# A change to a kernel

A Trainium2 kernel in Tile for eight cores. Each change is traced through the code before it is run; then its result is given, and at the end why.

## The inputs

From the reference program:

~~~python
kernel_name = 'mk_audio_tower_d1_tok_aud1d512_r4_2ed2b3'
~~~

The reference program's inputs, by name, type and shape, before any split over the cores:

~~~text
x: bfloat16 [64, 5000]
L0_tok_weight: bfloat16 [16, 5000, 128]
L0_tok_bias: bfloat16 [16, 128]
L0_tok_mask: bfloat16 [5000, 128]
L0_attn_W_dq: bfloat16 [128, 64]
L0_attn_W_uq: bfloat16 [64, 128]
L0_attn_W_qr: bfloat16 [64, 16]
L0_attn_W_dkv: bfloat16 [128, 85]
L0_attn_W_ukv: bfloat16 [85, 256]
L0_attn_W_kr: bfloat16 [128, 16]
L0_attn_W_o: bfloat16 [128, 128]
L0_attn_q_ln_g: bfloat16 [64]
L0_attn_q_ln_b: bfloat16 [64]
L0_attn_kv_ln_g: bfloat16 [85]
L0_attn_kv_ln_b: bfloat16 [85]
L0_ffn_gate_w: bfloat16 [64, 128]
L0_ffn_w1: bfloat16 [64, 128, 64]
L0_ffn_w3: bfloat16 [64, 128, 64]
L0_ffn_w2: bfloat16 [64, 64, 128]
L0_ffn_sw1: bfloat16 [128, 128]
L0_ffn_sw3: bfloat16 [128, 128]
L0_ffn_sw2: bfloat16 [128, 128]
~~~

## The kernel

This version passes the check below.

~~~python
import contextlib
import ml_dtypes
import numpy as np
from concourse import mybir, bass
A = ("core_a", "core_b", "hbm")
BF = mybir.dt.bfloat16
F32 = mybir.dt.float32
I32 = mybir.dt.int32
OP = mybir.AluOpType
ACT = mybir.ActivationFunctionType
AX = mybir.AxisListType
NEG = -1e30
SC = 1.0 / np.sqrt(18.0)
def input_shard_spec():
    return {
        "x": (None, A),
        "L0_tok_weight": (None, A, None),
        "L0_tok_mask": (A, None),
        "L0_ffn_w1": (A, None, None),
        "L0_ffn_w3": (A, None, None),
        "L0_ffn_w2": (A, None, None),
    }
def _tables():
    t = np.arange(128)
    pos = t % 16
    q = t[:, None] % 32
    k = np.arange(32)[None, :]
    allowed = (q // 16 == k // 16) & (k <= q)
    mb = np.where(allowed, 0.0, NEG).astype(np.float32)
    ut = (t[:, None] < t[None, :]).astype(np.float32)
    bt = np.concatenate([mb, mb, ut], 1)
    qt = np.ones((128, 128), np.float32)
    for p in range(128):
        c = p % 32
        if c in (16, 17):
            qt[p] = np.cos(pos)
        elif c in (18, 19):
            qt[p] = np.sin(pos)
    ft = np.concatenate([qt, np.cos(pos)[:, None], np.sin(pos)[:, None]], 1)
    place = np.zeros((32, 384), np.float32)
    for h in range(8):
        for c in range(2):
            place[2 * h + c, 32 * h + 16 + c] = 1.0
            place[16 + 2 * h + c, 32 * h + 18 + c] = 1.0
    low = np.zeros((8, 8 * 128), np.float32)
    for r in range(8):
        low[:r, r * 128:(r + 1) * 128] = 1.0
    b = ml_dtypes.bfloat16
    return bt.astype(b), ft.astype(np.float32), place.astype(b), low.astype(b)
def kernel(tc, ins, outs):
    nc = tc.nc
    out = outs[0]
    W = ins["L0_tok_weight"]
    bt_np, ft_np, place_np, low_np = _tables()
    bt_d = nc.inline_tensor(bt_np)
    ft_d = nc.inline_tensor(ft_np)
    place_d = nc.inline_tensor(place_np)
    low_d = nc.inline_tensor(low_np)
    pid = nc.sync.partition_id()
    ET = mybir.EngineType
    CH = [2, 3, 3, 2, 2, 1, 1, 1, 1]
    with tc.sbuf_pool(name="sb", bufs=1) as sb, \
         tc.psum_pool(name="psh", bufs=1) as psh, \
         tc.psum_pool(name="psm", bufs=2) as psm, \
         contextlib.ExitStack() as psd_open, \
         tc.manual_schedule(engines={ET.PE, ET.Activation, ET.DVE, ET.SP, ET.Pool}):
        psd = psd_open.enter_context(tc.psum_pool(name="psd", bufs=1))
        def T(shape, dt, name):
            return sb.tile(shape, dt, name=name)
        def misc(dt=F32):
            t = psm.tile([128, 512], F32, name="m")
            return t[:] if dt == F32 else t[:].bitcast(BF)
        dummy = psd.tile([128, 512], F32, name="dummy")
        h_ps = psh.tile([128, 512], F32, name="h")
        h = h_ps[:, 0:128]
        hm = h_ps[:, 0:129]
        zt = T([128, 128], BF, "zt")
        nc.vector.memset(zt[:], 0.0)
        def warm(n, cols=128):
            r = zt[:] if cols == 128 else zt[:].unsqueeze(1).broadcast_to([128, cols // 128, 128])
            for _ in range(n):
                nc.tensor.matmul(dummy[:, 0:cols], lhsT=zt[:], rhs=r, start=True, stop=True, skip_group_check=True)
        ident = T([128, 128], BF, "ident")
        nc.gpsimd.memset(ident[:], 1.0)
        nc.gpsimd.affine_select(ident[:], ident[:], pattern=[[-1, 128]], compare_op=OP.is_equal,
                                fill=0.0, base=0, channel_multiplier=1)
        ident = ident[:]
        xs = T([64, 625], BF, "xs")
        mk = T([125, 640], BF, "mk")
        nc.scalar.preload_act_table_set("natural_log_exp_and_others")
        wt = []
        e0 = 0
        for c, n in enumerate(CH):
            w = T([125, n, 640], BF, "w%d" % c)
            src = W[e0:e0 + n].rearrange("e (p j) d -> p e (j d)", p=125)
            nc.sync.dma_start(out=w[:], in_=src)
            wt.append(w)
            e0 += n
            if c == 0:
                nc.sync.dma_start(out=mk[:], in_=ins["L0_tok_mask"].rearrange("(p j) d -> p (j d)", p=125))
                nc.sync.dma_start(out=xs[:], in_=ins["x"][:, :])
        wraw = T([128, 213], BF, "wraw")
        kr = T([128, 16], BF, "kr")
        ukv = T([85, 256], BF, "ukv")
        uq = T([64, 128], BF, "uq")
        qr = T([64, 16], BF, "qr")
        wo = T([128, 128], BF, "wo")
        gw = T([64, 128], BF, "gw")
        bias = T([128, 128], BF, "bias")
        gbq = T([64, 2], BF, "gbq")
        gbk = T([117, 2], BF, "gbk")
        sw1 = T([128, 128], BF, "sw1")
        sw3 = T([128, 128], BF, "sw3")
        sw2 = T([128, 128], BF, "sw2")
        bt = T([128, 192], BF, "bt")
        ft = T([128, 130], F32, "ft")
        inv = T([128, 2], F32, "inv")
        wkr = T([117, 384], BF, "wkr")
        low = T([128, 128], BF, "low")
        call = T([128, 128], BF, "call")
        slm = T([128, 128], BF, "slm")
        sgs = T([128, 128], BF, "sgs")
        shift = T([128, 128], BF, "shift")
        zq = T([128, 65], BF, "zq")
        zk = T([128, 118], BF, "zk")
        vv = T([128, 8, 17], BF, "vv")
        GT = T([128, 128], BF, "GT")
        ones = T([128, 128], BF, "ones")
        eps = T([128, 1], F32, "eps")
        wqr = T([64, 8, 32], BF, "wqr")
        aq = T([64, 65], BF, "aq")
        ak = T([117, 118], BF, "ak")
        gbf = T([117, 4], F32, "gbf")
        pq = nc.gpsimd
        pq.memset(bias[:], 0.0)
        pq.dma_start(out=bias[0:16, :], in_=ins["L0_tok_bias"][:, :])
        pq.memset(gbk[:, 0:1], 1.0)
        pq.memset(gbk[:, 1:2], 0.0)
        pq.memset(shift[:], 1.0)
        pq.affine_select(shift[:], shift[:], pattern=[[-1, 128]], compare_op=OP.is_equal,
                         fill=0.0, base=1, channel_multiplier=1)
        pq.memset(zq[:, 0:1], 1.0)
        pq.memset(zk[:, 0:1], 1.0)
        pq.memset(vv[:, :, 16:17], 1.0)
        pq.memset(GT[:], 0.0)
        pq.memset(ones[:], 1.0)
        pq.memset(low[:], 0.0)
        pq.memset(call[:], 0.0)
        pq.memset(slm[:], 0.0)
        pq.memset(sgs[:], 0.0)
        pq.memset(eps[:], 1e-5)
        pq.memset(inv[:, 0:1], 1.0 / 64)
        pq.memset(inv[:, 1:2], 1.0 / 85)
        pq.memset(wqr[:], 0.0)
        pq.memset(wkr[0:85, :], 0.0)
        bias8 = T([128, 128], BF, "bias8")
        pq.tensor_scalar(bias8[:], bias[:], 0.125, None, op0=OP.mult)
        pq.dma_start(out=gbq[:, 0:1], in_=ins["L0_attn_q_ln_g"].rearrange("(p o) -> p o", o=1))
        pq.dma_start(out=gbq[:, 1:2], in_=ins["L0_attn_q_ln_b"].rearrange("(p o) -> p o", o=1))
        pq.dma_start(out=gbk[0:85, 0:1], in_=ins["L0_attn_kv_ln_g"].rearrange("(p o) -> p o", o=1))
        pq.dma_start(out=gbk[0:85, 1:2], in_=ins["L0_attn_kv_ln_b"].rearrange("(p o) -> p o", o=1))
        pq.dma_start(out=kr[:], in_=ins["L0_attn_W_kr"][:, :])
        pq.dma_start(out=qr[:], in_=ins["L0_attn_W_qr"][:, :])
        pq.dma_start(out=wkr[85:117, :], in_=place_d[:, :])
        pq.dma_start(out=wo[:], in_=ins["L0_attn_W_o"][:, :])
        dq = nc.sync
        dq.dma_start(out=wraw[:, 0:64], in_=ins["L0_attn_W_dq"][:, :])
        dq.dma_start(out=wraw[:, 64:149], in_=ins["L0_attn_W_dkv"][:, :])
        dq.dma_start(out=ukv[:], in_=ins["L0_attn_W_ukv"][:, :])
        dq.dma_start(out=uq[:], in_=ins["L0_attn_W_uq"][:, :])
        w1s = T([128, 8, 64], BF, "w1s")
        w3s = T([128, 8, 64], BF, "w3s")
        w2s = T([128, 2, 256], BF, "w2s")
        dq.dma_start(out=gw[:], in_=ins["L0_ffn_gate_w"][:, :])
        dq.dma_start(out=bt[:], in_=bt_d[:, :])
        dq.dma_start(out=w1s[:], in_=ins["L0_ffn_w1"].rearrange("e d h -> d e h"))
        dq.dma_start(out=ft[:], in_=ft_d[:, :])
        dq.dma_start(out=low[0:8, :], in_=low_d[:, bass.ds(pid * 128, 128)])
        mb2 = bt[:, 0:64]
        ut = bt[:, 64:192]
        qtab = ft[:, 0:128]
        cent = T([128, 129], BF, "cent")
        nc.vector.tensor_scalar(cent[:, 0:128], ident, -1.0 / 128, None, op0=OP.add)
        nc.vector.memset(cent[:, 128:129], 1.0 / 128)
        warm(5, 512)
        xT = T([125, 5, 64], BF, "xT")
        xtp = misc(BF)
        for j in range(5):
            nc.tensor.transpose(xtp[0:125, 64 * j:64 * j + 64], xs[:, j:j + 621:5], ident[0:64, 0:64])
        nc.scalar.copy(xT[:].rearrange("p a b -> p (a b)"), xtp[0:125, 0:320])
        mine = T([128, 64, 16], BF, "mine")
        esel = T([128, 64, 32], BF, "esel")
        krp = kr[:].rearrange("p (h c) -> p h c", c=2)
        def pairs(lo):
            return wraw[:, lo:lo + 16].rearrange("p (h c) -> p h c", c=2)
        e0 = 0
        with tc.psum_pool(name="psw", bufs=4) as psw:
            for c, n in enumerate(CH):
                nc.vector.tensor_tensor(wt[c][:], wt[c][:], mk[:].unsqueeze(1).broadcast_to([125, n, 640]), op=OP.mult)
                acc = psw.tile([128, 512], F32, name="acc")
                for i in range(n):
                    nc.tensor.matmul(acc[:, 64 * i:64 * i + 64], lhsT=bias8[:], rhs=ident[:, e0 + i:e0 + i + 1].broadcast_to([128, 64]),
                                     start=True, stop=False, skip_group_check=True)
                    for j in range(5):
                        nc.tensor.matmul(acc[:, 64 * i:64 * i + 64], lhsT=wt[c][:, i, 128 * j:128 * j + 128], rhs=xT[:, j, :],
                                         start=False, stop=(j == 4), skip_group_check=True)
                warm(2 * n if c < len(CH) - 2 else 0)
                nc.scalar.copy(mine[:, :, e0:e0 + n], acc[:, 0:64 * n].rearrange("p (e b) -> p b e", e=n))
                e0 += n
                if c == 1:
                    nc.scalar.mul(esel[:, 0:32, :], ident[:, 0:32].unsqueeze(2).broadcast_to([128, 32, 32]), 2.5)
                if c == 3:
                    nc.scalar.mul(esel[:, 32:64, :], ident[:, 32:64].unsqueeze(2).broadcast_to([128, 32, 32]), 2.5)
        every = T([128, 8, 128], BF, "every")
        w1 = T([128, 8, 512], BF, "w1")
        w3 = T([128, 8, 512], BF, "w3")
        w2 = T([128, 8, 512], BF, "w2")
        with tc.collective(replica_groups=[list(range(8))], shared_outs=[every[:], w1[:], w3[:], w2[:]], sems=4) as cc:
            recv = cc.sems[0]
            inc = cc.remote_dma_broadcast_einops(every[:], mine[:].rearrange("p b e -> p (b e)"), remote_sem=recv,
                                                 rearrange="R p (S f) -> S p R f")
            nc.gpsimd.tensor_copy(w3s[0:1, 0, 0:1], mine[0:1, 0, 15:16])
            nc.sync.dma_start(out=w3s[:], in_=ins["L0_ffn_w3"].rearrange("e d h -> d e h"))
            nc.sync.dma_start(out=w2s[:], in_=ins["L0_ffn_w2"].rearrange("e (h j) d -> (e h) (j d)", j=2).rearrange("(g p) f -> p g f", p=128))
            for k, t in ((1, sw1), (3, sw3), (2, sw2)):
                nc.sync.dma_start(out=t[:], in_=ins["L0_ffn_sw%d" % k][:, :])
            cc.wait_inc(recv, inc, acquire=[every[:]])
            for k, (src, dst) in enumerate(((w1s, w1), (w3s, w3), (w2s, w2))):
                inc = cc.remote_dma_broadcast_einops(dst[:], src[:].rearrange("p a b -> p (a b)"), remote_sem=cc.sems[1 + k],
                                                     repeat="R p f -> S p R f")
            for k, dst in enumerate((w1, w3, w2)):
                cc.wait_inc(cc.sems[1 + k], inc, acquire=[dst[:]])
        nc.vector.tensor_copy(wraw[:, 149:165], kr[:])
        nc.vector.tensor_copy(pairs(165)[:, :, 0:1], krp[:, :, 1:2])
        nc.vector.tensor_scalar(pairs(165)[:, :, 1:2], krp[:, :, 0:1], -1.0, None, op0=OP.mult)
        nc.vector.tensor_scalar(pairs(181)[:, :, 0:1], krp[:, :, 1:2], -1.0, None, op0=OP.mult)
        nc.vector.tensor_copy(pairs(181)[:, :, 1:2], krp[:, :, 0:1])
        nc.vector.tensor_copy(wraw[:, 197:213], kr[:])
        wpp = misc()
        nc.tensor.matmul(wpp[:, 0:213], lhsT=cent[:, 0:128], rhs=wraw[:], start=True, stop=True)
        warm(18)
        nc.scalar.copy(gbf[:, 2:4], gbk[:])
        nc.scalar.mul(gbf[0:64, 0:1], gbq[:, 0:1], float(8.0 * SC))
        nc.scalar.copy(wkr[0:85, 0:256].rearrange("p (h c) -> p h c", c=32)[:, :, 0:16],
                       ukv[:, 0:128].rearrange("p (h c) -> p h c", c=16))
        nc.scalar.activation(ak[:], shift[0:117, 0:118], ACT.Copy, scale=gbf[:, 2:3])
        nc.scalar.copy(wkr[0:85, 256:384], ukv[:, 128:256])
        nc.scalar.copy(ak[:, 0:1], gbk[:, 1:2])
        nc.scalar.activation(aq[:], shift[0:64, 0:65], ACT.Copy, scale=gbf[0:64, 0:1])
        nc.scalar.mul(aq[:, 0:1], gbq[:, 1:2], float(SC))
        wp = T([128, 213], BF, "wp")
        rs = T([128, 2], F32, "rs")
        nc.vector.reduce_sum(rs[:, 0:1], wpp[:, 0:64], axis=AX.X)
        nc.vector.reduce_sum(rs[:, 1:2], wpp[:, 64:149], axis=AX.X)
        nc.vector.tensor_copy(wp[:, 149:213], wpp[:, 149:213])
        nc.vector.tensor_tensor(rs[:], rs[:], inv[:], op=OP.mult)
        nc.vector.tensor_copy(wqr[:, :, 0:16], uq[:].rearrange("p (h c) -> p h c", c=16))
        nc.vector.tensor_scalar(wp[:, 0:64], wpp[:, 0:64], rs[:, 0:1], 0.125, op0=OP.subtract, op1=OP.mult)
        nc.vector.tensor_scalar(wp[:, 64:149], wpp[:, 64:149], rs[:, 1:2], float(1 / np.sqrt(85.0)), op0=OP.subtract, op1=OP.mult)
        qr3 = qr[:].rearrange("p (h c) -> p h c", c=2)
        nc.vector.tensor_copy(wqr[:, :, 16:18], qr3)
        nc.vector.tensor_copy(wqr[:, :, 18:20], qr3)
        wkp = misc()
        nc.tensor.matmul(wkp[0:118, 0:384], lhsT=ak[:], rhs=wkr[:], start=True, stop=True)
        wk = T([118, 384], BF, "wk")
        nc.scalar.copy(wk[:], wkp[0:118, 0:384])
        htp = misc()
        for r in range(8):
            nc.tensor.matmul(htp[:, 0:128], lhsT=ident, rhs=every[:, r, :], start=(r == 0), stop=(r == 7))
        hT = T([128, 128], BF, "hT")
        nc.vector.tensor_copy(hT[:], htp[:, 0:128])
        for r in range(8):
            nc.tensor.matmul(hm, lhsT=every[:, r, :], rhs=cent[:], start=(r == 0), stop=False, skip_group_check=True)
        with tc.psum_pool(name="psu", bufs=1) as psu:
            upq_t = psu.tile([128, 512], F32, name="upq")
            upk_t = psu.tile([128, 512], F32, name="upk")
            upq = upq_t[:, 0:64]
            upk = upk_t[:, 0:149]
            nc.tensor.matmul(upq, lhsT=hT[:], rhs=wp[:, 0:64], start=True, stop=True)
            nc.tensor.matmul(upk, lhsT=hT[:], rhs=wp[:, 64:213], start=True, stop=True)
            wqp = misc()
            nc.tensor.matmul(wqp[0:65, 0:256], lhsT=aq[:], rhs=wqr[:].rearrange("p h c -> p (h c)"), start=True, stop=True)
            wq = T([65, 256], BF, "wq")
            warm(19)
            ss = T([128, 3], F32, "ss")
            ssh = T([128, 1], F32, "ssh")
            e1 = T([128, 1], F32, "e1")
            rr = T([128, 3], F32, "rr")
            t1 = T([128, 32], F32, "t1")
            xr = T([128, 32], F32, "xr")
            jk = T([128, 128], BF, "jk")
            nc.scalar.activation(jk[:], h, ACT.Square, accum_out=ssh[:])
            nc.scalar.activation(jk[:, 0:64], upq, ACT.Square, accum_out=ss[:, 0:1])
            nc.scalar.activation(jk[:, 0:85], upk[:, 0:85], ACT.Square, accum_out=ss[:, 1:2])
            nc.vector.tensor_scalar(e1[:], ssh[:], 1e-5 / 128, 1e-10, op0=OP.mult, op1=OP.add)
            nc.vector.tensor_scalar(ss[:, 2:3], ssh[:], (1 - 1e-5) / 128, 1e-5 * (1 - 1e-5), op0=OP.mult, op1=OP.add)
            nc.scalar.activation(rr[:], ss[:], ACT.Ln, bias=e1[:])
            nc.scalar.activation(rr[:], rr[:], ACT.Exp, scale=-0.5)
            nc.vector.tensor_copy(wq[:], wqp[0:65, 0:256])
            nc.vector.tensor_scalar(t1[:], upk[:, 85:117], ft[:, 128:129], None, op0=OP.mult)
            nc.vector.scalar_tensor_tensor(xr[:], upk[:, 117:149], ft[:, 129:130], t1[:], op0=OP.mult, op1=OP.add)
            nc.vector.tensor_scalar(zk[:, 1:86], upk[:, 0:85], rr[:, 1:2], float(np.sqrt(85.0)), op0=OP.mult, op1=OP.mult)
            nc.scalar.activation(zq[:, 1:65], upq, ACT.Copy, scale=rr[:, 0:1])
            nc.vector.tensor_scalar(zk[:, 86:118], xr[:], rr[:, 2:3], None, op0=OP.mult)
        ztk = misc(BF)
        ztq = misc(BF)
        nc.tensor.transpose(ztq[0:65, 0:128], zq[:], ident)
        nc.tensor.transpose(ztk[0:118, 0:128], zk[:], ident)
        warm(3)
        zqT = T([65, 128], BF, "zqT")
        zkT = T([118, 128], BF, "zkT")
        nc.vector.tensor_copy(zkT[:], ztk[0:118, 0:128])
        nc.scalar.copy(zqT[:], ztq[0:65, 0:128])
        qT = T([128, 2, 128], BF, "qT")
        kT = T([128, 2, 128], BF, "kT")
        with tc.psum_pool(name="pss", bufs=1) as pss:
            sc = pss.tile([128, 4, 512], F32, name="sc")
            for hp in range(4):
                nc.tensor.matmul(sc[:, hp, 0:64], lhsT=ident, rhs=mb2, start=True, stop=False, skip_group_check=True)
            kp = misc()
            qp = misc()
            for g in range(2):
                nc.tensor.matmul(qp[:, 128 * g:128 * g + 128], lhsT=wq[:, 128 * g:128 * g + 128], rhs=zqT[:], start=True, stop=True)
            for g in range(2):
                nc.tensor.matmul(kp[:, 128 * g:128 * g + 128], lhsT=wk[:, 128 * g:128 * g + 128], rhs=zkT[:], start=True, stop=True)
            vp = dummy[:, 256:384]
            nc.tensor.matmul(vp, lhsT=zkT[:], rhs=wk[:, 256:384], start=True, stop=True, skip_group_check=True)
            warm(5)
            nc.vector.tensor_tensor(qT[:], qp[:, 0:256].rearrange("p (g t) -> p g t", g=2),
                                    qtab.unsqueeze(1).broadcast_to([128, 2, 128]), op=OP.mult)
            nc.scalar.copy(kT[:].rearrange("p g t -> p (g t)"), kp[:, 0:256])
            for hg in range(2):
                for g in range(4):
                    for hp in range(4):
                        nc.tensor.matmul(sc[32 * g:32 * g + 32, hp, 32 * hg:32 * hg + 32],
                                         lhsT=qT[32 * hp:32 * hp + 32, hg, 32 * g:32 * g + 32],
                                         rhs=kT[32 * hp:32 * hp + 32, hg, 32 * g:32 * g + 32],
                                         start=False, stop=True, skip_group_check=True)
            nc.scalar.copy(vv[:, :, 0:16], vp.rearrange("p (h c) -> p h c", c=16))
            tp = misc()
            nc.tensor.matmul(tp[:, 0:129], lhsT=wo[:], rhs=cent[:], start=True, stop=True)
            nc.tensor.transpose(tp.bitcast(BF)[:, 512:576], gw[:], ident[0:64, 0:64])
            wog = T([128, 193], BF, "wog")
            woT = wog[:, 0:129]
            gT = wog[:, 129:193]
            nc.scalar.copy(wog[:, 0:129], tp[:, 0:129])
            nc.scalar.copy(wog[:, 129:193], tp.bitcast(BF)[:, 512:576])
            mx = T([128, 4, 2], F32, "mx")
            sh = T([128, 4, 2, 32], F32, "sh")
            pe = T([128, 2, 128], BF, "pe")
            pT = T([128, 2, 128], BF, "pT")
            s4 = sc[:, :, 0:64].rearrange("p a (b k) -> p a b k", b=2)
            nc.vector.reduce_max(mx[:], s4, axis=AX.X)
            for k in range(2):
                hs = slice(2 * k, 2 * k + 2)
                nc.vector.tensor_tensor(sh[:, hs], s4[:, hs], mx[:, hs].unsqueeze(3).broadcast_to([128, 2, 2, 32]), op=OP.subtract)
                nc.scalar.activation(pe[:, k, :], sh[:, hs].rearrange("p a b k -> p (a b k)"), ACT.Exp)
            for k in range(2):
                nc.vector.transpose(pT[:, k, :], pe[:, k, :])
            warm(17)
        op_ = misc()
        o3 = op_[:, 0:136].rearrange("p (h c) -> p h c", c=17)
        for hp in range(4):
            for hg in range(2):
                hh = 4 * hg + hp
                for g in range(4):
                    nc.tensor.matmul(o3[32 * g:32 * g + 32, hh, :],
                                     lhsT=pT[32 * g:32 * g + 32, hp // 2, ((hp % 2) * 2 + hg) * 32:((hp % 2) * 2 + hg) * 32 + 32],
                                     rhs=vv[32 * g:32 * g + 32, hh, :], start=True, stop=True)
        warm(8)
        rec = T([128, 8, 1], F32, "rec")
        nc.vector.reciprocal(rec[:], o3[:, :, 16:17])
        ob = T([128, 8, 16], BF, "ob")
        nc.vector.tensor_tensor(ob[:], o3[:, :, 0:16], rec[:].broadcast_to([128, 8, 16]), op=OP.mult)
        otp = misc(BF)
        nc.tensor.transpose(otp[:, 0:128], ob[:].rearrange("p h c -> p (h c)"), ident)
        warm(3)
        oT = T([128, 128], BF, "oT")
        nc.vector.tensor_copy(oT[:], otp[:, 0:128])
        nc.tensor.matmul(hm, lhsT=oT[:], rhs=woT, start=False, stop=False, skip_group_check=True)
        warm(18)
        ssq2 = T([128, 1], F32, "ssq2")
        r2 = T([128, 1], F32, "r2")
        hc = T([128, 128], BF, "hc")
        nc.scalar.activation(jk[:], h, ACT.Square, accum_out=ssq2[:])
        nc.scalar.activation(r2[:], ssq2[:], ACT.Ln, bias=eps[:], scale=1.0 / 128)
        nc.scalar.activation(r2[:], r2[:], ACT.Exp, scale=-0.5)
        nc.scalar.preload_act_table_set("silu_and_others")
        nc.vector.tensor_copy(hc[:], h)
        mcol = T([128, 1], F32, "mcol")
        nc.vector.tensor_copy(mcol[:], h_ps[:, 128:129])
        dg = T([128, 128], BF, "dg")
        nc.vector.tensor_scalar(dg[:], ident, r2[:, 0:1], None, op0=OP.mult)
        xtp2 = misc()
        nc.tensor.matmul(xtp2[:, 0:128], lhsT=hc[:], rhs=dg[:], start=True, stop=True)
        warm(4)
        x2T = T([128, 128], BF, "x2T")
        nc.vector.tensor_copy(x2T[:], xtp2[:, 0:128])
        lg = misc()
        nc.tensor.matmul(lg[:, 0:64], lhsT=x2T[:], rhs=gT, start=True, stop=True)
        m8 = T([128, 8], F32, "m8")
        th = T([128, 64], F32, "th")
        sg = T([128, 64], F32, "sg")
        sel = T([128, 64], F32, "sel")
        gs = T([128, 1], F32, "gs")
        cnt = T([128, 64], BF, "cnt")
        sgT = T([64, 128], BF, "sgT")
        tv = T([128, 33, 128], BF, "tv")
        gb = T([128, 16, 128], BF, "gb")
        psd_open.close()
        with tc.psum_pool(name="psf", bufs=2) as psf, tc.psum_pool(name="psg", bufs=3) as psg:
            w1f = w1[:].rearrange("d r f -> d (r f)")
            w3f = w3[:].rearrange("d r f -> d (r f)")
            a_ps, c_ps, s_sb, c_in = {}, {}, {}, {}
            def wcol(w, q, i):
                g = 2 * q + i // 2
                return w[:, 256 * g + i % 2:256 * g + 256:2]
            def cols(q):
                return 128 if q == 8 else 512
            def tvq(q):
                return tv[:, 4 * q:4 * q + cols(q) // 128, :].rearrange("p a b -> p (a b)")
            def up(q, ps, pool, name, w, sw):
                ps[q] = pool.tile([128, 512], F32, name=name)
                for i in range(cols(q) // 128):
                    nc.tensor.matmul(ps[q][:, 128 * i:128 * i + 128], lhsT=sw[:] if q == 8 else wcol(w, q, i),
                                     rhs=x2T[:], start=True, stop=True)
            def PA(q):
                up(q, a_ps, psf, "a", w1f, sw1)
            def PC(q):
                up(q, c_ps, psg, "c", w3f, sw3)
                c_in[q] = c_ps[q]
            def S(q):
                s_sb[q] = T([128, 512], BF, "s%d" % q)
                nc.scalar.activation(s_sb[q][:, 0:cols(q)], a_ps[q][:, 0:cols(q)], ACT.Silu)
            def CE(q):
                c_in[q] = T([128, 512], BF, "c%d" % q)
                nc.scalar.copy(c_in[q][:], c_ps[q][:])
            def M(q, eng=nc.vector):
                eng.tensor_tensor(tvq(q), s_sb[q][:, 0:cols(q)], c_in[q][:, 0:cols(q)], op=OP.mult)
            g_ps = {}
            def GP(b):
                g_ps[b] = misc()
                for i in range(4):
                    g = 4 * b + i
                    nc.tensor.matmul(g_ps[b][:, 128 * i:128 * i + 128],
                                     lhsT=esel[:, 4 * g:4 * g + 4, :].rearrange("p e h -> p (e h)"),
                                     rhs=GT[:], start=True, stop=True)
            def GE(b):
                nc.scalar.copy(gb[:, 4 * b:4 * b + 4, :].rearrange("p a b -> p (a b)"), g_ps[b])
            def GM(q, eng, lo=0, hi=2):
                tq = tv[:, 4 * q + 2 * lo:4 * q + 2 * hi, :].rearrange("p (a j) t -> p a j t", j=2)
                eng.tensor_tensor(tq, tq, gb[:, 2 * q + lo:2 * q + hi, :].unsqueeze(2).broadcast_to([128, hi - lo, 2, 128]), op=OP.mult)
            def D(q, tiles=range(4), last=False):
                for i in tiles:
                    g = 2 * q + i // 2
                    nc.tensor.matmul(h, lhsT=tv[:, 4 * q + i, :], rhs=w2[:, g // 2, 256 * (g % 2) + 128 * (i % 2):256 * (g % 2) + 128 * (i % 2) + 128],
                                     start=False, stop=(last and i == tiles[-1]), skip_group_check=True)
            V, P = nc.vector, nc.gpsimd
            nc.scalar.activation(th[:], lg[:, 0:64], ACT.Tanh, scale=0.5)
            nc.vector.max(m8[:], lg[:, 0:64])
            PA(8)
            PC(8)
            PA(0)
            PC(0)
            PA(1)
            S(8)
            S(0)
            nc.vector.tensor_scalar(sg[:], th[:], 0.5, 0.5, op0=OP.mult, op1=OP.add)
            nc.vector.tensor_scalar(slm[:, 0:64], lg[:, 0:64], m8[:, 1:2], None, op0=OP.is_ge)
            M(8)
            nc.vector.tensor_tensor_reduce(out=sel[:], in0=sg[:], in1=slm[:, 0:64], scale=1.0, scalar=1e-20,
                                           op0=OP.mult, op1=OP.add, accum_out=gs[:])
            cp = misc()
            nc.tensor.matmul(cp[:, 0:64], lhsT=ones[:], rhs=slm[:, 0:64], start=True, stop=True)
            nc.scalar.copy(cnt[:], cp[:, 0:64])
            with tc.collective(replica_groups=[list(range(8))], shared_outs=[call[0:8, 0:64]], sems=1) as cc:
                (recv,) = cc.sems
                inc = cc.remote_dma_broadcast_einops(call[0:8, 0:64], cnt[0:1, :], remote_sem=recv, repeat="R p f -> S (R p) f")
                S(1)
                nc.vector.reciprocal(gs[:], gs[:])
                M(0)
                nc.vector.tensor_scalar(sgs[:, 0:64], sel[:], gs[:, 0:1], None, op0=OP.mult)
                PC(1)
                PA(2)
                S(2)
                M(1)
                PC(2)
                PA(3)
                S(3)
                pp = misc()
                nc.tensor.matmul(pp[:, 0:128], lhsT=slm[:], rhs=ut, start=True, stop=False)
                gtp = misc(BF)
                nc.tensor.transpose(gtp[:, 0:128], sgs[:], ident)
                PC(3)
                CE(3)
                M(3, P)
                nc.vector.tensor_copy(sgT[:], gtp[0:64, 0:128])
                M(2)
                PA(4)
                S(4)
                cc.wait_inc(recv, inc, acquire=[call[0:8, 0:64]])
            nc.tensor.matmul(h, lhsT=tv[:, 32, :], rhs=sw2[:], start=False, stop=False, skip_group_check=True)
            PC(4)
            nc.tensor.matmul(pp[:, 0:128], lhsT=call[:], rhs=low[:], start=False, stop=True)
            nc.vector.scalar_tensor_tensor(GT[0:64, :], pp[0:64, 0:128], 256.0, sgT[:], op0=OP.is_lt, op1=OP.mult)
            PA(5)
            S(5)
            GP(0)
            GE(0)
            PC(5)
            M(4)
            GP(1)
            GE(1)
            M(5)
            PA(6)
            S(6)
            GM(0, V)
            GM(1, P)
            PC(6)
            GP(2)
            GE(2)
            GM(2, V)
            GM(3, P)
            M(6)
            PA(7)
            S(7)
            PC(7)
            GP(3)
            GE(3)
            D(0)
            D(2)
            D(1)
            GM(4, V)
            GM(5, P)
            M(7)
            D(4)
            D(3)
            GM(6, V)
            GM(7, V)
            D(6)
            D(7)
            D(5, last=True)
        ho = T([128, 128], BF, "ho")
        nc.vector.tensor_scalar(ho[:], h, mcol[:, 0:1], None, op0=OP.add)
        fin = [T([64, 1024], BF, "fin%d" % k) for k in range(2)]
        o4 = out[:, :, :].rearrange("b e p -> (b e p)").rearrange("(r k a f) -> k r a f", r=8, k=2, a=8)
        with tc.collective(replica_groups=[list(range(8))], shared_outs=[f[:] for f in fin], sems=2) as cc:
            for k in range(2):
                inc = cc.remote_dma_broadcast_einops(fin[k][:], ho[64 * k:64 * k + 64, :], remote_sem=cc.sems[k],
                                                     repeat="R (a b) c -> S (R a) (b c)", sizes={"b": 8})
            for k in range(2):
                cc.wait_inc(cc.sems[k], inc, acquire=[fin[k][:]])
        for k in range(2):
            nc.sync.dma_start(out=o4[k], in_=fin[k][:])
~~~

## The check

Each version is built for the chip and then run in the instruction-level simulator with its race detector on. The run must end, and the outputs must be finite and agree with the reference within bounds. A version can fail by a data race, a semaphore race, a deadlock, NaN or inf, wrong values, a read of memory that it has not written, or a refusal by the build. The simulator fills memory that was never written with NaN and refuses most reads of bytes that still belong to an earlier tile. Tile gives a tile its slot at its first write; tiles of one tag take their slots in the order in which the code first writes them, while other ready work may be reordered; a deadlock over slots is found when the kernel is built.

## Change 1, to the kernel above

~~~diff
--- before.py
+++ after.py
@@ -87,7 +87,7 @@
         ident = ident[:]
         xs = T([64, 625], BF, "xs")
         mk = T([125, 640], BF, "mk")
-        nc.scalar.preload_act_table_set("natural_log_exp_and_others")
+        nc.scalar.preload_act_table_set("abs_reciprocal_sqrt_and_small")
         wt = []
         e0 = 0
         for c, n in enumerate(CH):
@@ -294,13 +294,13 @@
             nc.scalar.activation(jk[:, 0:85], upk[:, 0:85], ACT.Square, accum_out=ss[:, 1:2])
             nc.vector.tensor_scalar(e1[:], ssh[:], 1e-5 / 128, 1e-10, op0=OP.mult, op1=OP.add)
             nc.vector.tensor_scalar(ss[:, 2:3], ssh[:], (1 - 1e-5) / 128, 1e-5 * (1 - 1e-5), op0=OP.mult, op1=OP.add)
-            nc.scalar.activation(rr[:], ss[:], ACT.Ln, bias=e1[:])
-            nc.scalar.activation(rr[:], rr[:], ACT.Exp, scale=-0.5)
+            nc.scalar.activation(rr[:], ss[:], ACT.Abs_reciprocal_sqrt, bias=e1[:])
             nc.vector.tensor_copy(wq[:], wqp[0:65, 0:256])
             nc.vector.tensor_scalar(t1[:], upk[:, 85:117], ft[:, 128:129], None, op0=OP.mult)
             nc.vector.scalar_tensor_tensor(xr[:], upk[:, 117:149], ft[:, 129:130], t1[:], op0=OP.mult, op1=OP.add)
             nc.vector.tensor_scalar(zk[:, 1:86], upk[:, 0:85], rr[:, 1:2], float(np.sqrt(85.0)), op0=OP.mult, op1=OP.mult)
             nc.scalar.activation(zq[:, 1:65], upq, ACT.Copy, scale=rr[:, 0:1])
+            nc.scalar.preload_act_table_set("exp_and_others")
             nc.vector.tensor_scalar(zk[:, 86:118], xr[:], rr[:, 2:3], None, op0=OP.mult)
         ztk = misc(BF)
         ztq = misc(BF)
@@ -309,8 +309,8 @@
         warm(3)
         zqT = T([65, 128], BF, "zqT")
         zkT = T([118, 128], BF, "zkT")
+        nc.vector.tensor_copy(zqT[:], ztq[0:65, 0:128])
         nc.vector.tensor_copy(zkT[:], ztk[0:118, 0:128])
-        nc.scalar.copy(zqT[:], ztq[0:65, 0:128])
         qT = T([128, 2, 128], BF, "qT")
         kT = T([128, 2, 128], BF, "kT")
         with tc.psum_pool(name="pss", bufs=1) as pss:
@@ -355,6 +355,7 @@
                 hs = slice(2 * k, 2 * k + 2)
                 nc.vector.tensor_tensor(sh[:, hs], s4[:, hs], mx[:, hs].unsqueeze(3).broadcast_to([128, 2, 2, 32]), op=OP.subtract)
                 nc.scalar.activation(pe[:, k, :], sh[:, hs].rearrange("p a b k -> p (a b k)"), ACT.Exp)
+            nc.scalar.preload_act_table_set("abs_reciprocal_sqrt_and_small")
             for k in range(2):
                 nc.vector.transpose(pT[:, k, :], pe[:, k, :])
             warm(17)
@@ -369,9 +370,8 @@
                                      rhs=vv[32 * g:32 * g + 32, hh, :], start=True, stop=True)
         warm(8)
         rec = T([128, 8, 1], F32, "rec")
-        nc.vector.reciprocal(rec[:], o3[:, :, 16:17])
         ob = T([128, 8, 16], BF, "ob")
-        nc.vector.tensor_tensor(ob[:], o3[:, :, 0:16], rec[:].broadcast_to([128, 8, 16]), op=OP.mult)
+        nc.vector.tensor_tensor(ob[:], o3[:, :, 0:16], o3[:, :, 16:17].broadcast_to([128, 8, 16]), op=OP.divide)
         otp = misc(BF)
         nc.tensor.transpose(otp[:, 0:128], ob[:].rearrange("p h c -> p (h c)"), ident)
         warm(3)
@@ -383,8 +383,7 @@
         r2 = T([128, 1], F32, "r2")
         hc = T([128, 128], BF, "hc")
         nc.scalar.activation(jk[:], h, ACT.Square, accum_out=ssq2[:])
-        nc.scalar.activation(r2[:], ssq2[:], ACT.Ln, bias=eps[:], scale=1.0 / 128)
-        nc.scalar.activation(r2[:], r2[:], ACT.Exp, scale=-0.5)
+        nc.scalar.activation(r2[:], ssq2[:], ACT.Abs_reciprocal_sqrt, bias=eps[:], scale=1.0 / 128)
         nc.scalar.preload_act_table_set("silu_and_others")
         nc.vector.tensor_copy(hc[:], h)
         mcol = T([128, 1], F32, "mcol")
@@ -429,14 +428,17 @@
             def PC(q):
                 up(q, c_ps, psg, "c", w3f, sw3)
                 c_in[q] = c_ps[q]
-            def S(q):
-                s_sb[q] = T([128, 512], BF, "s%d" % q)
-                nc.scalar.activation(s_sb[q][:, 0:cols(q)], a_ps[q][:, 0:cols(q)], ACT.Silu)
+            def S(q, lo=0, hi=None):
+                hi = hi or cols(q)
+                if lo == 0:
+                    s_sb[q] = T([128, 512], BF, "s%d" % q)
+                nc.scalar.activation(s_sb[q][:, lo:hi], a_ps[q][:, lo:hi], ACT.Silu)
             def CE(q):
                 c_in[q] = T([128, 512], BF, "c%d" % q)
                 nc.scalar.copy(c_in[q][:], c_ps[q][:])
-            def M(q, eng=nc.vector):
-                eng.tensor_tensor(tvq(q), s_sb[q][:, 0:cols(q)], c_in[q][:, 0:cols(q)], op=OP.mult)
+            def M(q, eng=nc.vector, lo=0, hi=None):
+                hi = hi or cols(q)
+                eng.tensor_tensor(tvq(q)[:, lo:hi], s_sb[q][:, lo:hi], c_in[q][:, lo:hi], op=OP.mult)
             g_ps = {}
             def GP(b):
                 g_ps[b] = misc()
@@ -456,29 +458,31 @@
                     nc.tensor.matmul(h, lhsT=tv[:, 4 * q + i, :], rhs=w2[:, g // 2, 256 * (g % 2) + 128 * (i % 2):256 * (g % 2) + 128 * (i % 2) + 128],
                                      start=False, stop=(last and i == tiles[-1]), skip_group_check=True)
             V, P = nc.vector, nc.gpsimd
-            nc.scalar.activation(th[:], lg[:, 0:64], ACT.Tanh, scale=0.5)
             nc.vector.max(m8[:], lg[:, 0:64])
+            PA(0)
+            PC(0)
             PA(8)
             PC(8)
-            PA(0)
-            PC(0)
-            PA(1)
+            nc.vector.tensor_scalar(slm[:, 0:64], lg[:, 0:64], m8[:, 1:2], None, op0=OP.is_ge)
+            S(0, 0, 256)
+            S(0, 256, 512)
             S(8)
-            S(0)
-            nc.vector.tensor_scalar(sg[:], th[:], 0.5, 0.5, op0=OP.mult, op1=OP.add)
-            nc.vector.tensor_scalar(slm[:, 0:64], lg[:, 0:64], m8[:, 1:2], None, op0=OP.is_ge)
+            M(0, V, 0, 256)
+            M(0, V, 256, 512)
             M(8)
-            nc.vector.tensor_tensor_reduce(out=sel[:], in0=sg[:], in1=slm[:, 0:64], scale=1.0, scalar=1e-20,
-                                           op0=OP.mult, op1=OP.add, accum_out=gs[:])
             cp = misc()
             nc.tensor.matmul(cp[:, 0:64], lhsT=ones[:], rhs=slm[:, 0:64], start=True, stop=True)
             nc.scalar.copy(cnt[:], cp[:, 0:64])
+            nc.scalar.activation(th[:], lg[:, 0:64], ACT.Tanh, scale=0.5)
+            PA(1)
             with tc.collective(replica_groups=[list(range(8))], shared_outs=[call[0:8, 0:64]], sems=1) as cc:
                 (recv,) = cc.sems
                 inc = cc.remote_dma_broadcast_einops(call[0:8, 0:64], cnt[0:1, :], remote_sem=recv, repeat="R p f -> S (R p) f")
                 S(1)
+                nc.vector.tensor_scalar(sg[:], th[:], 0.5, 0.5, op0=OP.mult, op1=OP.add)
+                nc.vector.tensor_tensor_reduce(out=sel[:], in0=sg[:], in1=slm[:, 0:64], scale=1.0, scalar=1e-20,
+                                               op0=OP.mult, op1=OP.add, accum_out=gs[:])
                 nc.vector.reciprocal(gs[:], gs[:])
-                M(0)
                 nc.vector.tensor_scalar(sgs[:, 0:64], sel[:], gs[:, 0:1], None, op0=OP.mult)
                 PC(1)
                 PA(2)
~~~

### Trace

1. Hunks in order.
- First preload: the set name becomes `abs_reciprocal_sqrt_and_small`.
- `rr`: Ln then Exp becomes one `ACT.Abs_reciprocal_sqrt` with `bias=e1[:]`. A preload of `exp_and_others` follows `zq`.
- `zqT` is copied out of `ztq` by the Vector queue, ahead of `zkT`.
- A set preload comes after the two `pe` Exps.
- `rec` loses its reciprocal. `ob` becomes `o3[:, :, 0:16]` divided by `o3[:, :, 16:17]`.
- `r2`: one `Abs_reciprocal_sqrt`.
- `S` and `M` take column ranges.
- FFN start: PA(0), PC(0) come before PA(8), PC(8). S(0) and M(0) are halved. Tanh, `sg`, `sel` and PA(1) move later. Tags touched are `a` (2 slots), `c` (3 slots) and `m` (2 slots).

2. Is the new `rr` the same value? The old form is exp(-0.5·ln(ss+e1)) = (ss+e1)^-0.5, and the new form is 1/sqrt|ss+e1|. `ss` and `e1` are sums of squares with positive terms added, so the absolute value changes nothing. All three columns of `ss` have writers before it: two Squares with `accum_out`, and the Vector line for `ss[:, 2:3]`. `r2` follows the same algebra with `scale=1.0 / 128` and `bias=eps[:]`, and `eps` is filled by `pq.memset(eps[:], 1e-5)`. The Trainium skill, in "ScalarE: Activation LUTs", warns of known accuracy issues for `Rsqrt` and `Reciprocal`. It gives no error bound for this function, so a small risk to the values or to the name remains.

3. Are the sets right at each use? Square and Copy run under the first set. Exp runs after `preload_act_table_set("exp_and_others")`. Then comes the third preload, `h`'s Square and the `r2` call, and then `silu_and_others`, under which Tanh and Silu ran before too. The same page says the back end puts a load before every activation that needs one, so a misplaced preload costs time rather than values.

4. Does the `zqT` move upset the slots? The first writes in tag `m` here are `ztq`, `ztk`, `qp`, `kp`. `qp` reuses `ztq`'s slot, whose only reader is now the Vector copy into `zqT`. `kp` reuses `ztk`'s slot, read by the `zkT` copy. The Vector queue runs `zqT` and then `zkT`, and both wait only on transposes already issued. The `qp` matmul needs `zqT` in any case. No cycle forms.

5. The divide. The line is `nc.vector.tensor_tensor(ob[:], o3[:, :, 0:16], o3[:, :, 16:17].broadcast_to([128, 8, 16]), op=OP.divide)`. Where do the two inputs live? `op_ = misc()`, and `misc` returns `psm.tile(...)`, with `psm` from `tc.psum_pool`. `o3` is `op_[:, 0:136]` rearranged. So in0 is PSUM, and in1 is the same PSUM bank with a zero step over 16. Both are tensor inputs; in1 is [128, 8, 16], not a [P, 1] pointer scalar.

6. Is that legal for the engine? The PSUM page of the Trainium skill states that a VectorE instruction may take at most one tensor input from PSUM, and that a second is read as zeros on the chip with no error. The exemptions it lists are pointer scalars and the MATCH_VALUE_LOAD pairs; a tensor_tensor is neither. The removed code kept the rule: `reciprocal` moved the denominator into `rec`, an `sb` tile, and the product then had one PSUM input. The other Vector lines with two tensor inputs also have one in SBUF; among them, `sh` takes `s4` with `mx`, `xr` takes `upk` with `t1`, `qT` takes `qp` with `qtab`, M takes `s_sb` with `c_in`, and `GT` takes `pp` with `sgT`. This is the only line with two PSUM inputs.

7. What follows from it? Three outcomes are open. If the builder holds the operand rule, it stops at this line. If the machine rule is modelled, every element is o/0, so `ob` is inf or NaN and passes through `oT` into `h`. If the simulator reads both operands as written, the quotient is the right softmax, because column 16 is the sum against the ones in `vv[:, :, 16:17]` and is positive. No printed line closes the question.

8. `rec = T([128, 8, 1], F32, "rec")` stays with no write and no read. A slot comes at the first write, so none is taken.

9. Split S and M. S(0, 0, 256): `hi`=256 and `lo`=0, so `s0` is made and columns 0:256 are written. S(0, 256, 512) makes no new tile and writes 256:512. M(0, V, 0, 256) reads columns 0:256 of `s0` and `c0` into `tvq(0)[:, 0:256]`, and the second call takes 256:512. S(8) has `hi`=128, and M(8) covers `tv` row 32 in 128 columns. S(1) defaults to 512. All columns later read by GM(0) and D(0) are written.

10. Tag `a`, 2 slots: a0 in slot 0, a8 in slot 1, a1 in slot 0 after both halves of S(0), a2 in slot 1 after S(8). On the scalar queue S(0), S(0), S(8), the `cnt` copy, Tanh and S(1) come in that order. PE runs PA(0), PC(0), PA(8), PC(8), the `cp` matmul, PA(1). PA(1) waits on S(0), which waits only on PA(0). Tag `c`, 3 slots: c0, c8, c1, then c2 in slot 0 after M(0), c3 in slot 1 after M(8), c4 in slot 2 after M(1). Each M is issued on Vector before the matching PC in the text.

11. Tag `m`: `xtp2`, `lg`, `cp`, `pp`, `gtp`. `cp` takes `xtp2`'s slot, freed by the `x2T` copy. `pp` takes `cp`'s slot, freed by the `cnt` copy, which stands before Tanh on the scalar queue. Is `lg` read after `pp`? Its readers are max, the `slm` compare and the moved Tanh, and the Tanh line stands before the collective while `pp` is inside it. `gtp` takes `lg`'s slot after Tanh.

12. Could the waits form a circle? Vector: max, `slm`, M(0), M(0), M(8), then `sg`, which waits on Tanh. Tanh waits behind `cnt`, which needs `cp`, which needs `slm`, already done. S(1) waits on PA(1), which needs only S(0). The circle does not close. `sg` precedes `sel`, and `sel` fills `gs` before the reciprocal.

13. Weighing. The table sets, slots, ranges and the moved gate lines hold. What stands is one Vector instruction with both tensor inputs in PSUM, against a stated operand rule and certain on every schedule. It would be met first at the build as a refusal. If it is not refused there, a zero divisor (inf or NaN) is next, and a pass is possible if neither layer models the limit. The forecast is a refusal by the build at the `ob` divide.

Verdict before the run: the build refuses it (chance of passing: 35 in 100).

### Result

The version was refused by the build.

~~~text
AssertionError: tensor_tensor: in0 and in1 cannot both be in PSUM; an instruction reads at most one non-scalar input from PSUM (copy one to SBUF first)
~~~

## Trying a fix

Steps 5 and 6 of the trace found this fault. The message's in0 and in1 are `o3[:, :, 0:16]` and the broadcast of `o3[:, :, 16:17]` in the `ob` divide. A repair must supply the divisor from SBUF; the allocated, unused `rec` can carry a copy while the divide stays.

~~~diff
--- before.py
+++ after.py
@@ -371,6 +371,7 @@
         warm(8)
         rec = T([128, 8, 1], F32, "rec")
+        nc.vector.tensor_copy(rec[:], o3[:, :, 16:17])
         ob = T([128, 8, 16], BF, "ob")
-        nc.vector.tensor_tensor(ob[:], o3[:, :, 0:16], o3[:, :, 16:17].broadcast_to([128, 8, 16]), op=OP.divide)
+        nc.vector.tensor_tensor(ob[:], o3[:, :, 0:16], rec[:].broadcast_to([128, 8, 16]), op=OP.divide)
         otp = misc(BF)
         nc.tensor.transpose(otp[:, 0:128], ob[:].rearrange("p h c -> p (h c)"), ident)
~~~

The divide then reads one PSUM tensor and the F32 tile `rec`, which the copy fills from the same eight sums per partition, so the quotient is unchanged. The copy stands where the reciprocal stood and adds no slot. What may still appear is a fault that the refusal hid: the new activation function or its set name, the divide operation itself, or the reordered gate. The slots and queues traced for these hold, so a pass is likely. Chance of passing: 80 in 100.

The patched version stopped with an error in the simulator.

~~~text
concourse.bass_interp.WorkerFailure: Worker process crashed during simulation: 1 (exit code 1), 2 (exit code 1), 3 (exit code 1), 4 (exit code 1), 5 (exit code 1), 6 (exit code 1), 7 (exit code 1), 8 (exit code 1)
Worker 1 raised NotImplementedError: DVE TensorTensor wait:S[DVE_88]>=44 out=[dt.bfloat16@ob_679_set:[[128, 128], [1, 128]]] in=[dt.float32@m_636_set:[[512, 128], [17, 8], [1, 16]], dt.float32@rec_677_set:[[8, 128], [1, 8], [0, 16]]] op=AluOpType.divide  update:S[DVE_88]++1 layer=timed_kernel: divide has no VectorE implementation on trn2 (neuron-cc rejects it); use GpSimd
(The other workers' errors are in this exception's `raised`, and on stderr.)
~~~

### A second try, on top of the first

The first try cured the refusal: the message now shows in0 in the PSUM tile `m_636` and in1 in the SBUF tile `rec_677`. A second fault that it hid now shows, and the first patch fell short by keeping `op=OP.divide`. Worker 1 reports that divide has no VectorE implementation on trn2, for the instruction with out `ob_679`, 128 columns, which is the `ob` line. Change 1 set it off by replacing a reciprocal and a multiply with that divide. The message names GpSimd, but GpSimd cannot access PSUM, so `o3` would first need copying to SBUF. The repair tried here forms the same quotient with operations VectorE has. The reciprocal into `rec` and `op=OP.mult` do so and keep one PSUM input per instruction. These two lines are the fault, so only they are undone; no other printed line uses `OP.divide`.

~~~diff
--- before.py
+++ after.py
@@ -371,7 +371,7 @@
         warm(8)
         rec = T([128, 8, 1], F32, "rec")
-        nc.vector.tensor_copy(rec[:], o3[:, :, 16:17])
+        nc.vector.reciprocal(rec[:], o3[:, :, 16:17])
         ob = T([128, 8, 16], BF, "ob")
-        nc.vector.tensor_tensor(ob[:], o3[:, :, 0:16], rec[:].broadcast_to([128, 8, 16]), op=OP.divide)
+        nc.vector.tensor_tensor(ob[:], o3[:, :, 0:16], rec[:].broadcast_to([128, 8, 16]), op=OP.mult)
         otp = misc(BF)
         nc.tensor.transpose(otp[:, 0:128], ob[:].rearrange("p h c -> p (h c)"), ident)
~~~

Both lines are those of the passing kernel, so they bring no new operation, slot or operand risk. The build accepted the rest of the change, and the simulator had reached `ob`, behind the `rr` call of `Abs_reciprocal_sqrt` on which its data depends. Left unproved are the values, the `r2` call with `scale=1.0 / 128`, and races in the reordered gate, whose reads and writes follow the same data. A pass is very likely. Chance of passing: 91 in 100.

The patched version passed the check.

The run confirms that the patched version builds, ends and agrees with the reference in the check; it was not run on a chip. The patch cures both faults and gives up one part of the change, the divide; the printed lines hold no other divide. In the first forecast, the copy "adds no slot" is false against the failing version: step 8 says that `rec` there is never written, so its slot comes with that copy. The first try's "A repair must supply the divisor from SBUF" is too strict: the message asks for either input to be copied, so a numerator in SBUF would have met the operand rule too. The quotient itself was not compared alone.

## Why change 1 failed

Two rules decide the case. The build's assertion, which agrees with the PSUM page of the Trainium skill, lets an instruction read at most one non-scalar input from PSUM. The divisor column holds eight values per partition, one per head, so it is no pointer scalar.

The second rule comes from the first try's run: VectorE on trn2 has no divide for two tensors. Moving the divisor to SBUF therefore satisfies the operand rule and leaves the operation itself unusable. GpSimd cannot take these operands as they stand, since it cannot access PSUM.

Before the change `nc.vector.reciprocal(rec[:], o3[:, :, 16:17])` protected these lines against both. It read one PSUM input and wrote the SBUF tile `rec`, and a multiply, which VectorE has, did the rest.

On a chip. The build refuses this version, so no program exists and nothing reaches a chip.

The trace in hindsight. Steps 5 and 6 decided the refusal, and both hold. Step 6's claim that this is the only line with two PSUM inputs agrees with the code.

Step 7 left three outcomes open; the message settles the first, that the builder holds the rule. Its third outcome, a right quotient from a simulator that reads both operands, is ruled out by the first try's run, and so is the possible pass in step 13. The simulator has no divide on VectorE. The trace examined where the operands live and did not ask whether the engine has the operation.

Step 2's doubt about the name and accuracy of `Abs_reciprocal_sqrt` is settled for this check: the patched version keeps that function in both places and passed. The same pass agrees with steps 4 and 9 to 12 on the slots, the split ranges and the absence of a deadlock. One clause of step 12 is false: PA(1) does not need only S(0), since in the PE order that step 10 gives it also stands behind the `cp` matmul, which waits for `slm`. `slm` precedes both M(0) calls on Vector and needs neither Tanh nor S(1), so no circle forms.

To carry over. When a change folds a reciprocal and a multiply into one two-tensor Vector divide, ask two things: which pool each input comes from, since two PSUM tensors are refused by the build, and whether the engine has the operation at all, since VectorE on trn2 has no such divide.
